# A change to a kernel

A Trainium2 kernel in raw Bass. Each change is traced through the code before it is run; then its result is given, and at the end why.

## The inputs

From the reference program:

~~~python
kernel_name = 'mk_audio_tower_d2_tok_aud1d768_r4_823f70'
~~~

The reference program's inputs, by name, type and shape:

~~~text
x: float32 [16, 40000]
L0_tok_mel_filters: float32 [40, 51]
L0_tok_dct: float32 [13, 40]
L0_tok_w_proj: float32 [13, 192]
L0_tok_b_proj: float32 [192]
L0_attn_w_qkv: float32 [192, 576]
L0_attn_w_proj: float32 [192, 192]
L0_attn_b_proj: float32 [192]
L0_ffn_Wr: float32 [192, 8]
L0_ffn_br: float32 [8]
L0_ffn_Wgu: float32 [8, 192, 384]
L0_ffn_bgu: float32 [8, 384]
L0_ffn_Wd: float32 [8, 192, 192]
L0_ffn_bd: float32 [8, 192]
L1_attn_w_qkv: float32 [576, 192]
L1_attn_b_qkv: float32 [576]
L1_attn_w_proj: float32 [192, 192]
L1_attn_b_proj: float32 [192]
L1_attn_projection: float32 [64, 16]
L1_ffn_router_w: float32 [16, 192]
L1_ffn_w1: float32 [192, 3072]
L1_ffn_w2: float32 [3072, 192]
~~~

## The kernel

This version passes the check below. Parts that the changes do not touch are left out, as marked.

~~~python
from contextlib import ExitStack
import numpy as np
import concourse.bass as bass
from concourse import mybir
F32 = mybir.dt.float32
ALU = mybir.AluOpType
ACT = mybir.ActivationFunctionType
AX = mybir.AxisListType
B = 16
P = 125
N = 2 * P
G = 2 * B
C = 192
HEADS = 12
DH = C // HEADS
VW = DH + 1
FRAME = 100
BINS = FRAME // 2 + 1
MELS = 40
MFCC = 13
TOPK = 100
# ... lines 22 to 24 left out
T1 = 24
# ... lines 26 to 29 left out
ALPHA = 1.702
LIMIT = 7.0
BIG = 3.0e38
# ... lines 33 to 38 stand in the diff
        self.eng, self.sem, self.k = eng, sem, 0
    def start(self):
        self.eng.sem_clear(self.sem)
        self.k = 0
    def mark(self, ins):
        self.k += 1
        ins.then_inc(self.sem, 1)
    def wait(self):
        self.eng.wait_ge(self.sem, self.k)
    def link(self, ins):
        self.mark(ins)
        self.wait()
def ge(eng, sem, value):
    if isinstance(value, int) and value <= 0:
        return
    eng.wait_ge(sem, value)
def batches(eng, body):
    body(0, 0, True, False)
    body(1, 1, False, False)
    with eng.Fori(2, B - 2, 2) as i:
        body(i, 0, False, False)
# ... lines 60 to 65 stand in the diff
            return ctx.enter_context(nc.sbuf_tensor(name, shape, F32))
# ... lines 67 to 83 stand in the diff
            sizes = {k: x for k, x in zip(names, shape[1:])}
            return v.rearrange(f"p ({' '.join(names)}) -> p {' '.join(names)}", **sizes)
# ... lines 86 to 91 stand in the diff
        lge = own([MELS, 2, CH])
        mf = own([MFCC, 2, CH])
        st6 = sb("st6", [P, 2, 6])
        mvb = sb("mvb", [P, 2, 2])
        hb = sb("hb", [P, 2, C])
        carrier = sb("carrier", [128, 4])
        mv = [sb(f"mv{i}", [P, G, 2]) for i in range(4)]
        std = sb("std", [P, G, 1])
        rstd = [sb(f"rstd{i}", [P, G, 1]) for i in range(4)]
# ... lines 101 to 115 stand in the diff
        lg = sb("lg", [P, 2, 16])
        rep = sb("rep", [P, 2, 16])
        r8 = sb("r8", [P, 2, 8])
        t8 = sb("t8", [P, 2, 8])
        dl = sb("dl", [P, 2, 16])
        el = sb("el", [P, 2, 16])
        em = sb("em", [P, 2, 16])
        den = sb("den", [P, 2, 1])
        rden = sb("rden", [P, 2, 1])
        comb = sb("comb", [P, 2, 16])
        combT = sb("combT", [16, 2, N])
        phase()
        crows = [own([1, E0 * N])]
        cbcs = [own([128, 2, E0, N])]
        cmid = own([128, 2, E0 // 2, N])
        gate = own([128, 2, N])
        tanh = own([128, 2, N])
        up = own([128, 2, N])
        gc = own([128, 2, N])
        act = own([128, 2, N])
# ... lines 136 to 143 stand in the diff
        phase()
        qT = own([128, 2, 2, 2, N])
        bhalf = sb("bhalf", [128, 4])
        qp = own([128, 2 * 3, N])
        kp = own([P, 2, HEADS * M])
        cbd = sb("cbd", [128, HEADS // 2, 2 * VW])
# ... lines 150 to 162 left out
        xt_ps = [sem(f"xt_ps{i}") for i in range(4)]
        xt_set = [sem(f"xt_set{i}") for i in range(4)]
        qk_ps, qk_set = sem("qk_ps"), sem("qk_set")
# ... lines 166 to 172 stand in the diff
        ot_ps = [sem("ot_psA"), sem("ot_psC")]
        ot_set = [sem("ot_setA"), sem("ot_setC")]
        proj_ps = [sem("proj_psA"), sem("proj_psC")]
        h_set = {k: sem("h_set_" + k) for k in "ABCD"}
# ... lines 177 to 195 left out
        ctx_ps, ctx_set = sem("ctx_ps"), sem("ctx_set")
        co_ps = sem("co_ps")
# ... lines 198 to 204 stand in the diff
        }
        n_loads = {k: 16 * len(v) for k, v in LOADS.items()}
# ... lines 207 to 209 left out
            return s if s < E0 else s - E0
        @block.sync
# ... lines 212 to 217 stand in the diff
        def _(pool):
            pool.memset(ones[:], 1.0)
            pool.memset(c_log[:], EPS_LOG)
            pool.memset(c_ln[:], EPS_LN)
            pool.memset(vaug[:], 1.0)
            pool.memset(cbd[:], 0.0)
            pool.memset(lg[:], -BIG)
            pool.memset(carrier[0:1, 1:4], 0.0)
            pool.memset(t8[:], -BIG).then_inc(consts_set, 1)
            def spread(m, b, p):
# ... lines 228 to 230 left out
                pool.tensor_tensor(carrier[0:1, 1:2], carrier[0:1, 2:3], carrier[0:1, 2:3], ALU.add)
# ... lines 232 to 241 left out
            for m in (0, 1):
                def body(b, p, first, last, m=m):
                    if first:
                        spread(m, 0, 0)
                    if not last:
                        spread(m, b + 1, 1 - p)
                batches(pool, body)
        @block.tensor
        def _(pe):
            ident = w["ident"]
# ... lines 252 to 264 left out
            def x_transpose(ph, b, p):
                pe.wait_ge(xn_set[ph], b + 1)
                transposes(xn[:, p, :, :], bank[0]).then_inc(xt_ps[ph], 1)
# ... lines 268 to 309 left out
            def a_qk(b, p):
                pe.wait_ge(xt_set[0], b + 1)
# ... lines 312 to 354 stand in the diff
                transposes(o_sb[:].rearrange("p g a d -> p g (a d)"), dst).then_inc(ot_ps[k], 1)
            def project(k, b, dst, wp, bp, hs):
# ... lines 357 to 361 left out
                    ins = two_k(o, lambda t, r: oT[0:r, t, half * P:half * P + P],
                                lambda t, r: wp[0:r, t, :], start=False)
# ... lines 364 to 400 stand in the diff
                pe.wait_ge(xt_set[MO[m]["ph"]], b + 1)
                E = MO[m]["E"]
# ... lines 403 to 405 left out
            def comb_transpose(m, b, p):
                pe.wait_ge(comb_set[m], b + 1)
                E = MO[m]["E"]
                for half in (0, 1):
                    ins = pe.transpose(bank[4][0:E, 64 + half * P:64 + half * P + P],
                                       comb[:, half, 0:E], ident[0:P, 0:P])
# ... lines 412 to 419 left out
                    tiles = [w["d_1"][:, :, 128 * t:128 * t + 128] for t in (2 * s, 2 * s + 1)]
# ... lines 421 to 443 left out
            def moe(m):
# ... lines 445 to 448 left out
                def body(b, p, first, last):
                    if first:
                        x_transpose(ph, 0, 0)
                        route(m, 0, 0)
                        comb_transpose(m, 0, 0)
                    for s in range(12):
                        m_up(m, b, p, s)
                        if s >= 2:
                            m_down(m, b, p, s - 2)
                        elif not first:
                            m_down(m, b - 1, 1 - p, 10 + s)
                        if not last:
                            if s == 4:
                                x_transpose(ph, b + 1, 1 - p)
                            if s == 5:
                                route(m, b + 1, 1 - p)
                            if s == 8:
                                comb_transpose(m, b + 1, 1 - p)
# ... lines 467 to 472 left out
            def c_qk(b, p):
                pe.wait_ge(xt_set[2], b + 1)
                ge(pe, cq_set, 4 * b)
                for i in (0, 1):
                    for tile, (_, cols) in enumerate(KT):
                        at = i * C + 128 * tile
# ... lines 479 to 486 left out
            def c_qp(b, p):
                pe.wait_ge(cq_set, 4 * b + 4)
                for u in range(3):
                    ge(pe, f_set, 7 * b + u - 1)
                    for i in (0, 1):
                        pair = 2 * u + i
# ... lines 493 to 516 left out
            def c_out(b, p):
                pe.wait_ge(ctx_set, b + 1)
                ge(pe, o_set[1], b)
                for half in (0, 1):
                    for t in range(HEADS // 2):
                        at = (half * HEADS + 2 * t) * VW
# ... lines 523 to 551 left out
        def _(sc):
            sc.wait_ge(consts_set, 1)
            for c in range(NCH + 1):
# ... lines 555 to 561 left out
                if c >= 1:
# ... lines 563 to 565 left out
                    sc.activation(lge[:, k % 2, :], bank[4][0:MELS, 0:CH], ACT.Ln,
                                  bias=c_log[0:MELS, :]).then_inc(log_set, 1)
            def norm_std(ph):
                sc.wait_ge(stat_set[ph], B)
                sc.activation(std[:], mv[ph][:, :, 1:2], ACT.Sqrt, bias=c_ln[0:P, :]).then_inc(std_set[ph], 1)
            def x_copy(ph, b, p, users):
                sc.wait_ge(xt_ps[ph], b + 1)
                for s, v in users:
                    ge(sc, s, v)
                sc.copy(xT[:, p, 0, :], bank[0][:, 0:N])
                sc.copy(xT[0:C - 128, p, 1, :], bank[0][0:C - 128, N:2 * N]).then_inc(xt_set[ph], 1)
            def o_copy(k, b, src):
                sc.wait_ge(ot_ps[k], b + 1)
                ge(sc, proj_ps[k], b)
                sc.copy(oT[:, 0, :], src[:, 0:N])
                sc.copy(oT[0:C - 128, 1, :], src[0:C - 128, N:2 * N]).then_inc(ot_set[k], 1)
            norm_std(0)
            def a_qk(b, p):
# ... lines 584 to 591 stand in the diff
                for half in (0, 1):
# ... lines 593 to 637 stand in the diff
                sc.wait_ge(ct_ps[m], b + 1)
                ge(sc, row_set[m], 16 * (b - 1))
                if m == 0:
                    ge(sc, down_ps[0], 12 * (b - 1))
                sc.copy(combT[0:E, p, :], bank[4][0:E, 64:64 + N]).then_inc(ct_set[m], 1)
# ... lines 643 to 645 left out
            def store(b, p):
                sc.wait_ge(h_set["D"], b + 1)
                sc.dma_start(out[b], osb[:, p, :, :]).then_inc(stored[p], 16)
            def r_exp(m, b):
                E = MO[m]["E"]
                sc.wait_ge(dl_set[m], b + 1)
                sc.activation(el[:, :, 0:E], dl[:, :, 0:E], ACT.Exp).then_inc(el_set[m], 1)
            def moe(m):
                ph = MO[m]["ph"]
                norm_std(ph)
                def body(b, p, first, last):
                    if first:
                        x_copy(ph, 0, 0, [])
                        r_exp(m, 0)
                        ct_copy(m, 0, 0)
                    for s in range(12):
                        if m == 0:
                            sc.wait_ge(gate_set, 12 * b + s + 1)
                            ge(sc, act_set, 12 * b + s - 1)
                            sc.activation(tanh[:, s % 2, :], gate[:, s % 2, :], ACT.Tanh,
                                          scale=ALPHA / 2).then_inc(tanh_set, 1)
                        else:
                            sc.wait_ge(up_ps[1], 12 * b + s + 1)
                            ge(sc, hid_set[1], 12 * b + s - 1)
                            sc.activation(gl[:, s % 2, :, :].rearrange("p i n -> p (i n)"),
                                          bank[1 + s % 3][:, 0:2 * N],
                                          ACT.Gelu_apprx_tanh).then_inc(gelu_set, 1)
                        if m == 1 and s == 5 and not first:
                            store(b - 1, 1 - p)
                        if not last:
                            if s == 4:
                                x_copy(ph, b + 1, 1 - p, [(up_ps[m], 12 * b)])
                            if s == 6:
                                r_exp(m, b + 1)
                            if s == 8:
                                ct_copy(m, b + 1, 1 - p)
# ... lines 682 to 684 left out
            def c_qk(b, p):
                sc.wait_ge(cq_ps, b + 1)
                ge(sc, f_ps, 7 * (b - 1))
                for i in (0, 1):
                    for tile, (_, rows) in enumerate(KT):
                        sc.activation(qT[0:rows, p, i, tile, :],
                                      bank[1 + i][0:rows, tile * N:(tile + 1) * N], ACT.Identity,
                                      bias=bhalf[0:rows, 2 * i + tile:2 * i + tile + 1],
                                      scale=float(DH) ** -0.25).then_inc(cq_set, 1)
# ... lines 694 to 714 left out
            for p in (0, 1):
                sc.wait_ge(stored[p], 8 * B)
        @block.vector
        def _(dv):
# ... lines 719 to 721 left out
            dv.tensor_scalar(bhalf[:], w["c_bqk"][:], float(DH) ** -0.25, None, ALU.mult).then_inc(bhalf_set, 1)
            dv.tensor_scalar(bup1[:], w["b_bu"][:], 1.0, None, ALU.add).then_inc(bup1_set, 1)
            dv.tensor_scalar(bd2[:], w["b_bd"][:], 2.0, None, ALU.mult).then_inc(bd2_set, 1)
            stats = Chain(dv, stat_step)
            def carry():
                dv.memset(carrier[0:1, 0:1], 0.0)
            def statistics(ph, b):
                for half in (0, 1):
                    stats.mark(dv.bn_stats(st6[:, half, :], hb[:, half, :]))
                stats.wait()
                for half in (0, 1):
                    stats.mark(dv.bn_aggr(mvb[:, half, :], st6[:, half, :]))
                stats.wait()
                dv.tensor_copy(mv[ph][:, bass.ds(2 * b, 2), :], mvb[:]).then_inc(stat_set[ph], 1)
            def norm_rstd(ph):
                dv.wait_ge(std_set[ph], 1)
                dv.reciprocal(rstd[ph][:], std[:]).then_inc(rstd_set[ph], 1)
                dv.wait_ge(rstd_set[ph], 1)
            def normalise(ph, b, p):
                ge(dv, xt_ps[ph], b - 1)
                for half in (0, 1):
                    g = 2 * b + half
                    ins = dv.tensor_scalar(xn[:, p, half, :], h[:, g, :], mv[ph][:, g, 0:1],
                                           rstd[ph][:, g, :], ALU.subtract, ALU.mult)
                ins.then_inc(xn_set[ph], 1)
            def residual(ph, b, acc, ready, value, hs):
                stats.start()
                dv.wait_ge(ready, value)
                hv = h[:, bass.ds(2 * b, 2), :].rearrange("p g c -> p (g c)")
                hn = hb[:].rearrange("p g c -> p (g c)")
                ins = dv.tensor_tensor(hn, hv, acc[0:P, 0:2 * C], ALU.add)
                stats.link(ins)
                dv.tensor_copy(hv, hn).then_inc(hs, 1)
                statistics(ph, b)
            for c in range(NCH + 1):
# ... lines 757 to 760 left out
                if c >= 1:
                    k = c - 1
                    dv.wait_ge(tok_ps, k + 1)
                    for j in (0, 1):
                        stats.start()
                        stats.link(dv.tensor_copy(hb[:].rearrange("p g c -> p (g c)"), bank[6 + j][0:P, 0:2 * C]))
# ... lines 767 to 800 stand in the diff
                dv.wait_ge(ready, value)
                ge(dv, ot_ps[k], b)
                v = src[0:P, 0:2 * HEADS * VW].rearrange("p (g a w) -> p (g a) w", g=2, a=HEADS)
                dv.reciprocal(rsum[:].rearrange("p g a o -> p (g a) o"), v[:, :, DH:VW]).then_inc(rsum_set[k], 1)
                dv.wait_ge(rsum_set[k], b + 1)
# ... lines 806 to 824 stand in the diff
                E = MO[m]["E"]
                steps.start()
                dv.wait_ge(lg_ps[m], b + 1)
                steps.link(dv.tensor_copy(lg[:, :, 0:E],
                                          bank[4][0:P, 0:2 * E].rearrange("p (g e) -> p g e", g=2)))
                for half in (0, 1):
                    steps.mark(dv.max(r8[:, half, :], lg[:, half, 0:E]))
                steps.wait()
                if m == 0:
                    steps.link(dv.tensor_copy(t8[:, :, 0:2], r8[:, :, 0:2]))
                best = t8 if m == 0 else r8
                dv.tensor_tensor(dl[:, :, 0:E], lg[:, :, 0:E], r8[:, :, 0:1].to_broadcast([P, 2, E]),
                                 ALU.subtract).then_inc(dl_set[m], 1)
                for half in (0, 1):
                    steps.mark(dv.match_replace(rep[:, half, 0:16], best[:, half, :], lg[:, half, 0:16], BIG))
                steps.wait()
# ... lines 841 to 848 left out
                dv.tensor_tensor(comb[:, :, 0:E], em[:, :, 0:E],
                                 rden[:].to_broadcast([P, 2, E]), ALU.mult).then_inc(comb_set[m], 1)
            def m0_first(b, p, s):
# ... lines 852 to 856 left out
                dv.tensor_scalar(gate[:, s % 2, :], U[:, 0:N], w["b_bg"][:, s:s + 1], LIMIT,
                                 ALU.add, ALU.min).then_inc(gate_set, 1)
                ge(dv, hid_set[0], 12 * b + s - 1)
                dv.tensor_scalar(up[:, s % 2, :], U[:, N:2 * N], bup1[:, s:s + 1], LIMIT + 1.0,
                                 ALU.add, ALU.min).then_inc(u_set, 1)
# ... lines 862 to 865 left out
                dv.tensor_tensor(gc[:, s % 2, :], gate[:, s % 2, :], c, ALU.mult).then_inc(gc_set, 1)
            def m0_second(b, p, s):
                dv.wait_ge(tanh_set, 12 * b + s + 1)
                dv.wait_ge(gc_set, 12 * b + s + 1)
                dv.scalar_tensor_tensor(act[:, s % 2, :], tanh[:, s % 2, :], 1.0, gc[:, s % 2, :],
                                        ALU.add, ALU.mult).then_inc(act_set, 1)
# ... lines 872 to 874 left out
                dv.scalar_tensor_tensor(hid[:, s % 2, 0, :], up[:, s % 2, :], 1.0 - LIMIT,
                                        act[:, s % 2, :], ALU.max, ALU.mult).then_inc(hid_set[0], 1)
            def m1_hidden(b, p, s):
# ... lines 878 to 885 left out
                dv.tensor_tensor(hid[:, s % 2, :, :], gl[:, s % 2, :, :], c, ALU.mult).then_inc(hid_set[1], 1)
            def finish(m, b, p):
# ... lines 888 to 890 left out
                else:
                    dv.wait_ge(down_ps[1], 12 * b + 12)
                    ge(dv, stored[p], 8 * (b - p))
                    dv.tensor_tensor(osb[:, p, :, :].rearrange("p g c -> p (g c)"),
                                     h[:, bass.ds(2 * b, 2), :].rearrange("p g c -> p (g c)"),
                                     D[0:P, 0:2 * C], ALU.add).then_inc(h_set["D"], 1)
            def moe(m):
# ... lines 898 to 900 left out
                def body(b, p, first, last):
                    if first:
                        normalise(ph, 0, 0)
                        router(m, 0, 0, steps)
                    for s in range(12):
                        if m == 0:
                            m0_first(b, p, s)
                            if s >= 1:
                                m0_second(b, p, s - 1)
                            elif not first:
                                m0_second(b - 1, 1 - p, 11)
                        else:
                            m1_hidden(b, p, s)
                        if s == 3 and not first:
                            finish(m, b - 1, 1 - p)
                        if not last:
                            if s == 3:
                                normalise(ph, b + 1, 1 - p)
                            if s == 6:
                                router(m, b + 1, 1 - p, steps)
# ... lines 921 to 937 left out
            def c_kfeatures(b, p):
                for half in (0, 1):
                    for tile, at, n in ((0, 0, 512), (1, 512, 256)):
                        u = 3 + 2 * half + tile
                        dv.wait_ge(f_ps, 7 * b + u + 1)
                        feature(kp[:, half, at:at + n], feat_bank(p, u)[0:P, 0:n]).then_inc(f_set, 1)
# ... lines 944 to 973 left out
def _moe_order():
    e = np.arange(E0)[:, None] * C
    return np.concatenate([(e + np.arange(128)).ravel(), (e + np.arange(128, C)).ravel()])
def kernel(x, L0_tok_mel_filters, L0_tok_dct, L0_tok_w_proj, L0_tok_b_proj, L0_attn_w_qkv,
# ... lines 978 to 983 left out
    x = np.asarray(x)
    a["frames"] = x.reshape(G, P, 160)[:, :, :FRAME].transpose(2, 0, 1).reshape(FRAME, B * N)
    a["dre"], a["dim"] = _dft()
    a["melT"] = np.asarray(L0_tok_mel_filters).T
    a["dctT"] = np.asarray(L0_tok_dct).T
# ... lines 989 to 994 stand in the diff
    a["a_qk"] = _pack(z.reshape(C, -1)).reshape(128, 2, 3, 2, 128)
    a["a_v"] = _pack(wqkv[:, 2 * C:])
    a["a_p"] = _pack(np.asarray(L0_attn_w_proj))
    a["a_bp"] = np.asarray(L0_attn_b_proj)[None]
    order = _moe_order()
    wgu = np.asarray(L0_ffn_Wgu).transpose(1, 0, 2)
    bgu = np.asarray(L0_ffn_bgu)
    a["b_r"] = _pack(np.asarray(L0_ffn_Wr))
    a["b_br"] = np.asarray(L0_ffn_br)[None]
# ... lines 1004 to 1007 left out
    a["b_d"] = np.asarray(L0_ffn_Wd).reshape(E0 * C, C)[order].reshape(T0, 128, C).transpose(1, 0, 2)
# ... lines 1009 to 1036 left out
~~~

## The check

Each version is built for the chip and then run in the instruction-level simulator with its race detector on. The run must end, and the outputs must be finite and agree with the reference within bounds. A version can fail by a data race, a semaphore race, a deadlock, NaN or inf, wrong values, a read of memory that it has not written, or a refusal by the build. The simulator fills memory that was never written with NaN and refuses most reads of bytes that still belong to an earlier tile.

## Change 1, to the kernel above

~~~diff
--- before.py
+++ after.py
@@ -33,6 +33,15 @@
 CH = 2 * N
 NCH = B * N // CH
 ROUNDS = (TOPK + 7) // 8
+WINDOW = 16
+AIM = TOPK - WINDOW // 2 - 0.5
+GUESS = 0.2833 / 2.7
+SLOPE = 1.0 / (2.7 * 193.2)
+FAR = 4096.0
+UH = 4
+UT = 2 * UH
+UNITS = 3 * B
+UB = 6
 KT = [(0, 128), (1, C - 128)]
 class Chain:
     def __init__(self, eng, sem):
@@ -60,6 +69,26 @@
         body(i + 1, 1, False, False)
     body(B - 2, 0, False, False)
     body(B - 1, 1, False, True)
+def unit(b, g, p, k):
+    n = g - k
+    bb, gg, pp = b + n // 3, n % 3, (p + n // 3) % 2
+    if isinstance(bb, int) and not 0 <= bb < B:
+        return None
+    return bb, gg, pp, 3 * bb + gg, 3 * pp + gg
+def periods(eng, body):
+    for b in (0, 1):
+        for g in range(3):
+            body(b, g, b)
+    with eng.Fori(2, B - 2, 2) as i:
+        for p in (0, 1):
+            for g in range(3):
+                body(i + p, g, p)
+    for b in (B - 2, B - 1, B):
+        for g in range(3):
+            body(b, g, b % 2)
+    body(B + 1, 0, (B + 1) % 2)
+def has(b):
+    return not isinstance(b, int) or 0 <= b < B
 def build(nc, d, out):
     with ExitStack() as ctx:
         def sb(name, shape):
@@ -67,17 +96,20 @@
         def sem(name):
             return ctx.enter_context(nc.semaphore(name))
         bank = [ctx.enter_context(nc.psum_tensor(f"bank{i}", [128, 512], F32)) for i in range(8)]
-        w = {name: sb("w_" + name, list(ap.shape)) for name, ap in d.items() if name != "frames"}
+        pair = sb("pair", [128, 8 * N])
+        w = {name: sb("w_" + name, list(ap.shape)) for name, ap in d.items()
+             if name not in ("frames", "d_1", "d_2")}
         h = sb("h", [P, G, C])
-        arena = sb("arena", [128, 12 * 1000])
+        arena = sb("arena", [128, UB * UT * (N + 1)])
+        late = sb("late", [128, 2 * 128 * T1 + T1 * C])
         at = [0]
         def phase():
             at[0] = 0
-        def own(shape):
+        def own(shape, area=arena):
             n = int(np.prod(shape[1:]))
             at[0] += n
-            assert at[0] <= arena.shape[1]
-            v = arena[0:shape[0], at[0] - n:at[0]]
+            assert at[0] <= area.shape[1], (at[0], area.shape)
+            v = area[0:shape[0], at[0] - n:at[0]]
             names = "abcde"[:len(shape) - 1]
             if len(names) == 1:
                 return v
@@ -86,6 +118,9 @@
         ones = sb("ones", [1, 128])
         c_log = sb("c_log", [128, 1])
         c_ln = sb("c_ln", [128, 1])
+        phase()
+        w["d_1"] = own([128, 2, 128 * T1], late)
+        w["d_2"] = own([128, T1, C], late)
         phase()
         frames = own([FRAME, B * N])
         sq = own([BINS, 2, 2, CH])
@@ -101,15 +136,37 @@
         xn = sb("xn", [P, 2, 2, C])
         xT = sb("xT", [128, 2, 2, N])
         phase()
-        qk = own([128, 2, 3, 2, N])
+        s_sb = own([P, UB, UT, N + 1])
+        phase()
+        qk = own([128, 2, 3, 2, N + 1], late)
+        work = own([P, 2, N], late)
+        e_sb = own([P, 2, 2, N], late)
+        p_sb = own([P, 2, 2, N], late)
+        pT = own([P, 2, 2, N], late)
+        rowmax = own([P, UB, UT], late)
+        nmx = own([P, UB, UT], late)
+        thr = own([P, UB, UT], late)
+        t_lo = own([P, UB, UT], late)
+        y_lo = own([P, UB, UT], late)
+        t_hi = own([P, UB, UT], late)
+        y_hi = own([P, UB, UT], late)
+        above = own([P, UB, UT], late)
+        signs = own([P, 3, UT], late)
+        tiny = own([P, 4, UT], late)
+        rank = own([P, 2, UT], late)
+        m16 = own([P, 2, 16], late)
+        m8 = own([P, 8], late)
+        k1 = own([P, 2], late)
+        kth = own([P, 2, 2], late)
+        kfull = own([P, UT], late)
+        fast = own([P, 1], late)
+        bad = own([P, 1], late)
+        badf = own([1, 1], late)
+        junk = own([P, UT * N // 2], late).bitcast(mybir.dt.bfloat16).rearrange("p (t n) -> p t n", t=UT)
+        side = ctx.enter_context(nc.sbuf_tensor("side", [P, 2, UT], mybir.dt.int32))
+        badi = ctx.enter_context(nc.sbuf_tensor("badi", [1, 1], mybir.dt.int32))
+        mk = pair[0:P, :].bitcast(mybir.dt.bfloat16).rearrange("p (m t n) -> p m t n", m=2, t=UT)
         vaug = sb("vaug", [P, 2, 2, HEADS, VW])
-        s_sb = own([P, 2, 2, N])
-        work = own([P, 2, N])
-        m8 = sb("m8", [P, 2, 2, 8])
-        nmx = sb("nmx", [P, 2, 2, 1])
-        e_sb = own([P, 2, 2, N])
-        p_sb = own([P, 2, 2, N])
-        pT = own([P, 2, 2, N])
         rsum = sb("rsum", [P, 2, HEADS, 1])
         o_sb = sb("o_sb", [P, 2, HEADS, DH])
         oT = sb("oT", [128, 2, N])
@@ -136,8 +193,8 @@
         phase()
         crows.append(own([1, E1 * N]))
         cbcs.append(own([128, 2, E1, N]))
-        hid = sb("hid", [128, 2, 2, N])
-        gl = sb("gl", [128, 2, 2, N])
+        hid, gl = (pair[:, 4 * N * i:4 * N * (i + 1)].rearrange("p (a i n) -> p a i n", a=2, i=2)
+                   for i in (0, 1))
         osb = sb("osb", [P, 2, 2, C])
         bd2 = sb("bd2", [E0, C])
         bup1 = sb("bup1", [128, T0])
@@ -166,7 +223,11 @@
         v_ps, v_set = sem("v_ps"), sem("v_set")
         s_ps, s_set = sem("s_ps"), sem("s_set")
         top_step = sem("top_step")
-        nmx_set, e_set, p_set = sem("nmx_set"), sem("e_set"), sem("p_set")
+        thr_set = [sem(f"thr_set{i}") for i in range(4)]
+        signs_set = [sem(f"signs_set{i}") for i in range(3)]
+        bad_set, bad_ps, bad_read = sem("bad_set"), sem("bad_ps"), sem("bad_read")
+        full_step = sem("full_step")
+        e_set, p_set = sem("e_set"), sem("p_set")
         pt_ps, pt_set, pv_ps = sem("pt_ps"), sem("pt_set"), sem("pv_ps")
         rsum_set = [sem("rsum_setA"), sem("rsum_setC")]
         o_set = [sem("o_setA"), sem("o_setC")]
@@ -198,7 +259,7 @@
         block = ctx.enter_context(nc.Block())
         LOADS = {
             "tok": ["dre", "dim", "melT", "dctT", "wtok", "btok"],
-            "a": ["ident", "a_qk", "a_v", "a_p", "a_bp"],
+            "a": ["iota", "ident", "a_qk", "a_v", "a_p", "a_bp"],
             "b": ["b_r", "b_br", "b_g", "b_u", "b_bg", "b_bu", "b_d", "b_bd"],
             "c": ["c_qk", "c_bqk", "c_v", "c_bv", "c_bd", "c_p", "c_bp"],
             "d": ["d_r", "d_1", "d_2"],
@@ -212,6 +273,8 @@
         def _(sp):
             sp.dma_start(frames, d["frames"]).then_inc(loaded["tok"], 16)
             for k in ("tok", "a", "b", "c", "d"):
+                if k == "d":
+                    sp.wait_ge(h_set["A"], B)
                 for name in LOADS[k]:
                     sp.dma_start(w[name][:], d[name]).then_inc(loaded[k], 16)
         @block.gpsimd
@@ -312,43 +375,58 @@
                 for j in range(3):
                     if j != 1:
                         ge(pe, qk_set, 3 * b + j - (j == 2))
+                    elif not isinstance(b, int) or b > 0:
+                        pe.wait_ge(v_set, b)
                     for i in (0, 1):
                         ins = two_k(bank[1 - j % 2][:, i * N:(i + 1) * N],
                                     lambda t, r: w["a_qk"][0:r, t, j, i, :],
                                     lambda t, r: xT[0:r, p, t, :])
                     ins.then_inc(qk_ps, 1)
             def a_v(b, p):
-                pe.wait_ge(qk_set, 3 * b + 2)
+                pe.wait_ge(qk_set, 3 * b + 3)
                 token_major(bank[0], b, p, w["a_v"], C).then_inc(v_ps, 1)
-            def a_scores(b, p, s):
-                pe.wait_ge(qk_set, 3 * b + s // 4 + 1)
-                ge(pe, s_set, 12 * b + s - 1)
-                r = 32 * (s % 4)
-                for half in (0, 1):
-                    ins = pe.matmul(bank[2 + s % 2][0:P, half * N:(half + 1) * N],
-                                    qk[r:r + DH, p, s // 4, 0, half * P:half * P + P],
-                                    qk[r:r + DH, p, s // 4, 1, :], start=True, stop=True)
-                ins.then_inc(s_ps, 1)
-            def a_pt(b, p, s):
-                pe.wait_ge(p_set, 12 * b + s + 1)
-                ge(pe, pt_set, 12 * b + s)
+            def a_scores(u):
+                b, g, p, n, _ = u
+                if g == 0:
+                    pe.wait_ge(qk_set, 3 * b + 3)
+                for s in range(UH):
+                    ge(pe, s_set, UH * n + s - 1)
+                    if s == 0:
+                        ge(pe, bad_read, n - 3)
+                    r = 32 * s
+                    for half in (0, 1):
+                        ins = pe.matmul(bank[2 + s % 2][0:P, half * (N + 1):(half + 1) * (N + 1)],
+                                        qk[r:r + DH, p, g, 0, half * P:half * P + P],
+                                        qk[r:r + DH, p, g, 1, :], start=True, stop=True)
+                    ins.then_inc(s_ps, 1)
+            def a_flag(n):
+                pe.wait_ge(bad_set, n + 1)
+                ge(pe, bad_read, n)
+                if not isinstance(n, int) or n + 3 < UNITS:
+                    pe.wait_ge(s_set, UH * (n + 3) + 3)
+                pe.transpose(bank[2][0:1, 0:P], bad[:], ident[0:P, 0:P]).then_inc(bad_ps, 1)
+            def a_pt(u, s):
+                n = u[3]
+                pe.wait_ge(p_set, UH * n + s + 1)
+                ge(pe, pt_set, UH * n + s)
                 for kh in (0, 1):
                     for half in (0, 1):
                         ins = pe.transpose(
                             bank[4][0:P, kh * N + half * P:kh * N + half * P + P],
                             p_sb[:, s % 2, half, kh * P:kh * P + P], ident[0:P, 0:P])
                 ins.then_inc(pt_ps, 1)
-            def a_pv(b, p, s):
-                pe.wait_ge(pt_set, 12 * b + s + 1)
-                if s == 0:
+            def a_pv(u, s):
+                b, g, p, n, _ = u
+                pe.wait_ge(pt_set, UH * n + s + 1)
+                if g == 0 and s == 0:
                     pe.wait_ge(v_set, b + 1)
                     ge(pe, o_set[0], b)
                 for half in (0, 1):
-                    at = (half * HEADS + s) * VW
+                    at = (half * HEADS + UH * g + s) * VW
                     for kh in (0, 1):
                         ins = pe.matmul(bank[5][0:P, at:at + VW],
                                         pT[:, s % 2, kh, half * P:half * P + P],
-                                        vaug[:, p, kh, s, :], start=kh == 0, stop=kh == 1)
+                                        vaug[:, p, kh, UH * g + s, :], start=kh == 0, stop=kh == 1)
                 ins.then_inc(pv_ps, 1)
             def o_transpose(k, b, dst):
                 pe.wait_ge(o_set[k], b + 1)
@@ -364,37 +442,36 @@
                 ins.then_inc(proj_ps[k], 1)
             def a_proj(b):
                 project(0, b, bank[7], w["a_p"], w["a_bp"][:], h_set["A"])
-            def a_body(b, p, first, last):
-                if first:
-                    x_transpose(0, 0, 0)
-                    a_qk(0, 0)
-                    a_v(0, 0)
-                for s in range(HEADS):
-                    a_scores(b, p, s)
-                    if s >= 1:
-                        a_pt(b, p, s - 1)
-                    elif not first:
-                        a_pt(b - 1, 1 - p, HEADS - 1)
-                    if s >= 2:
-                        a_pv(b, p, s - 2)
-                    elif not first:
-                        a_pv(b - 1, 1 - p, HEADS - 2 + s)
-                    if s == 3 and not first:
-                        o_transpose(0, b - 1, bank[6])
-                    if s == 4 and not first:
-                        a_proj(b - 1)
-                    if not last:
-                        if s == 7:
-                            pe.wait_ge(v_set, b + 1)
-                            x_transpose(0, b + 1, 1 - p)
-                        if s == 8:
-                            a_qk(b + 1, 1 - p)
-                        if s == 9:
-                            a_v(b + 1, 1 - p)
-            batches(pe, a_body)
-            a_pt(B - 1, 1, HEADS - 1)
-            a_pv(B - 1, 1, HEADS - 2)
-            a_pv(B - 1, 1, HEADS - 1)
+            x_transpose(0, 0, 0)
+            a_qk(0, 0)
+            def a_period(b, g, p):
+                new, old, last = unit(b, g, p, 0), unit(b, g, p, 4), unit(b, g, p, 5)
+                for s in range(UH):
+                    if s == UH - 1:
+                        if new:
+                            a_scores(new)
+                        if unit(b, g, p, 3):
+                            a_flag(3 * b + g - 3)
+                    if old:
+                        a_pt(old, s)
+                    if s == 0 and last:
+                        a_pv(last, UH - 1)
+                    if s > 0 and old:
+                        a_pv(old, s - 1)
+                    if g == 1 and s == 2 and has(b - 2):
+                        o_transpose(0, b - 2, bank[6])
+                    if g == 2 and s == 1 and has(b + 1):
+                        pe.wait_ge(v_set, b + 1)
+                        x_transpose(0, b + 1, 1 - p)
+                if g == 1:
+                    if has(b):
+                        a_v(b, p)
+                    if has(b - 2):
+                        a_proj(b - 2)
+                if g == 2 and has(b + 1):
+                    a_qk(b + 1, 1 - p)
+            periods(pe, a_period)
+            a_pv(unit(B + 1, 0, 1, 4), UH - 1)
             o_transpose(0, B - 1, bank[6])
             a_proj(B - 1)
             def route(m, b, p):
@@ -584,8 +661,9 @@
                 for j in range(3):
                     sc.wait_ge(qk_ps, 3 * b + j + 1)
                     ge(sc, s_ps, 12 * (b - 1))
-                    sc.copy(qk[:, p, j, :, :].rearrange("q i n -> q (i n)"),
-                            bank[1 - j % 2][:, 0:2 * N]).then_inc(qk_set, 1)
+                    sc.copy(qk[:, p, j, 0, 0:N], bank[1 - j % 2][:, 0:N])
+                    sc.activation(qk[:, p, j, 1, 0:N], bank[1 - j % 2][:, N:2 * N], ACT.Copy,
+                                  accum_out=qk[:, p, j, 1, N:N + 1]).then_inc(qk_set, 1)
             def a_v(b, p):
                 sc.wait_ge(v_ps, b + 1)
                 ge(sc, pv_ps, 12 * (b - 1))
@@ -593,45 +671,65 @@
                     ins = sc.copy(vaug[:, p, half, :, 0:DH],
                                   bank[0][0:P, half * C:(half + 1) * C].rearrange("p (a d) -> p a d", a=HEADS))
                 ins.then_inc(v_set, 1)
-            def a_s(b, s):
-                sc.wait_ge(s_ps, 12 * b + s + 1)
-                ge(sc, p_set, 12 * b + s - 1)
-                sc.copy(s_sb[:, s % 2, :, :].rearrange("p g n -> p (g n)"),
-                        bank[2 + s % 2][0:P, 0:2 * N]).then_inc(s_set, 1)
-            def a_pt(b, s):
-                sc.wait_ge(pt_ps, 12 * b + s + 1)
-                ge(sc, pv_ps, 12 * b + s - 1)
+            def a_s(u):
+                n, ub = u[3:]
+                ge(sc, p_set, UH * (n - 5))
+                for s in range(UH):
+                    sc.wait_ge(s_ps, UH * n + s + 1)
+                    sc.copy(s_sb[:, ub, 2 * s:2 * s + 2, :].rearrange("p t n -> p (t n)"),
+                            bank[2 + s % 2][0:P, 0:2 * (N + 1)]).then_inc(s_set, 1)
+            def a_count(u, k):
+                n, ub = u[3:]
+                sc.wait_ge(thr_set[k], n + 1)
+                ge(sc, thr_set[k + 1], n)
+                before = n + 2 if k == 2 else n
+                ge(sc, signs_set[(k + 1) % 3], min(before, UNITS) if isinstance(n, int) else before)
+                for t in range(UT):
+                    ins = sc.activation(junk[:, t, :], s_sb[:, ub, t, 0:N], ACT.Sign,
+                                        bias=thr[:, ub, t:t + 1], scale=-1.0,
+                                        accum_out=signs[:, k, t:t + 1])
+                ins.then_inc(signs_set[k], 1)
+            def a_pt(u, s):
+                n = u[3]
+                sc.wait_ge(pt_ps, UH * n + s + 1)
+                ge(sc, pv_ps, UH * n + s - 1)
                 sc.copy(pT[:, s % 2, :, :].rearrange("p g n -> p (g n)"),
                         bank[4][0:P, 0:2 * N]).then_inc(pt_set, 1)
-            def a_exp(b, s):
-                sc.wait_ge(nmx_set, 12 * b + s + 1)
-                for half in (0, 1):
-                    ins = sc.activation(e_sb[:, s % 2, half, :], s_sb[:, s % 2, half, :], ACT.Exp,
-                                        bias=nmx[:, s % 2, half, :], scale=float(DH) ** -0.5)
+            def a_exp(u, s):
+                n, ub = u[3:]
+                ge(sc, p_set, UH * n + s - 1)
+                for half in (0, 1):
+                    t = 2 * s + half
+                    ins = sc.activation(e_sb[:, s % 2, half, :], s_sb[:, ub, t, 0:N], ACT.Exp,
+                                        bias=nmx[:, ub, t:t + 1], scale=float(DH) ** -0.5)
                 ins.then_inc(e_set, 1)
-            def a_body(b, p, first, last):
-                if first:
-                    x_copy(0, 0, 0, [])
-                    a_qk(0, 0)
-                    a_v(0, 0)
-                for s in range(HEADS):
-                    a_s(b, s)
-                    if s >= 1:
-                        a_pt(b, s - 1)
-                    elif not first:
-                        a_pt(b - 1, HEADS - 1)
-                    a_exp(b, s)
-                    if s == 3 and not first:
-                        o_copy(0, b - 1, bank[6])
-                    if not last:
-                        if s == 7:
-                            x_copy(0, b + 1, 1 - p, [(v_ps, b)])
-                        if s == 8:
-                            a_qk(b + 1, 1 - p)
-                        if s == 9:
-                            a_v(b + 1, 1 - p)
-            batches(sc, a_body)
-            a_pt(B - 1, HEADS - 1)
+            x_copy(0, 0, 0, [])
+            a_qk(0, 0)
+            def a_period(b, g, p):
+                old, last = unit(b, g, p, 4), unit(b, g, p, 5)
+                for s in range(UH):
+                    if old:
+                        a_exp(old, s)
+                    if s < 3:
+                        if unit(b, g, p, 3 - s):
+                            a_count(unit(b, g, p, 3 - s), 2 - s)
+                    elif unit(b, g, p, 0):
+                        a_s(unit(b, g, p, 0))
+                    if s == 0 and last:
+                        a_pt(last, UH - 1)
+                    if s > 0 and old:
+                        a_pt(old, s - 1)
+                    if g == 2 and s == 1 and has(b + 1):
+                        x_copy(0, b + 1, 1 - p, [(v_ps, b)])
+                if g == 1:
+                    if has(b - 2):
+                        o_copy(0, b - 2, bank[6])
+                    if has(b):
+                        a_v(b, p)
+                if g == 2 and has(b + 1):
+                    a_qk(b + 1, 1 - p)
+            periods(sc, a_period)
+            a_pt(unit(B + 1, 0, 1, 4), UH - 1)
             o_copy(0, B - 1, bank[6])
             def ct_copy(m, b, p):
                 E = MO[m]["E"]
@@ -767,34 +865,123 @@
                         dv.tensor_copy(h[:, 4 * k + 2 * j:4 * k + 2 * j + 2, :], hb[:]).then_inc(tok_set, 1)
                         statistics(0, 2 * k + j)
             norm_rstd(0)
-            top = Chain(dv, top_step)
+            flag = dv.alloc_register("flag")
+            top, full = Chain(dv, top_step), Chain(dv, full_step)
             scale = float(DH) ** -0.5
-            def top_k(b, s):
-                dv.wait_ge(s_set, 12 * b + s + 1)
-                ge(dv, p_set, 12 * b + s - 1)
+            def a_start(u):
+                n, ub = u[3:]
+                dv.wait_ge(s_set, UH * (n + 1))
                 carry()
                 top.start()
-                src = [s_sb[:, s % 2, half, :] for half in (0, 1)]
-                for r in range(ROUNDS):
-                    for half in (0, 1):
-                        top.mark(dv.max(m8[:, s % 2, half, :], src[half] if r == 0 else work[:, half, :]))
-                    top.wait()
-                    if r == 0:
-                        ge(dv, e_set, 12 * b + s - 1)
-                        dv.tensor_scalar(nmx[:, s % 2, :, :], m8[:, s % 2, :, 0:1], -scale, None,
-                                         ALU.mult).then_inc(nmx_set, 1)
-                    if r < ROUNDS - 1:
-                        for half in (0, 1):
-                            top.mark(dv.match_replace(work[:, half, :], m8[:, s % 2, half, :],
-                                                      src[half] if r == 0 else work[:, half, :], -BIG))
-                        top.wait()
-            def mask(b, s):
-                dv.wait_ge(e_set, 12 * b + s + 1)
-                ge(dv, pt_ps, 12 * b + s - 1)
-                kth = (TOPK - 1) % 8
-                for half in (0, 1):
-                    ins = dv.scalar_tensor_tensor(p_sb[:, s % 2, half, :], s_sb[:, s % 2, half, :],
-                                                  m8[:, s % 2, half, kth:kth + 1], e_sb[:, s % 2, half, :],
+                top.link(dv.tensor_reduce(rowmax[:, ub, :], s_sb[:, ub, :, 0:N], AX.X, ALU.max))
+                way, mx = tiny[:, 0, :], rowmax[:, ub, :]
+                top.mark(dv.tensor_scalar(nmx[:, ub, :], mx, -scale, None, ALU.mult))
+                top.mark(dv.memset(y_lo[:, ub, :], FAR))
+                top.mark(dv.memset(y_hi[:, ub, :], -FAR))
+                top.link(dv.scalar_tensor_tensor(way, s_sb[:, ub, :, N], -1.0 / N, mx, ALU.mult, ALU.add))
+                top.link(dv.scalar_tensor_tensor(thr[:, ub, :], way, GUESS - 1.0, mx, ALU.mult, ALU.add))
+                top.mark(dv.scalar_tensor_tensor(t_lo[:, ub, :], way, -FAR * SLOPE, thr[:, ub, :],
+                                                 ALU.mult, ALU.add))
+                top.wait()
+                dv.scalar_tensor_tensor(t_hi[:, ub, :], way, FAR * SLOPE, thr[:, ub, :],
+                                        ALU.mult, ALU.add).then_inc(thr_set[0], 1)
+            def a_step(u, k):
+                n, ub = u[3:]
+                dv.wait_ge(signs_set[k], n + 1)
+                started = n + k + 1
+                ge(dv, thr_set[0], min(started, UNITS) if isinstance(n, int) else started)
+                if k < 2:
+                    ge(dv, thr_set[k + 2], n)
+                carry()
+                top.start()
+                y, a, c, t = tiny[:, 0, :], tiny[:, 1, :], tiny[:, 2, :], thr[:, ub, :]
+                middle = N - 2 * AIM
+                top.mark(dv.tensor_scalar(side[:, 0, :], signs[:, k, :], middle, None, ALU.is_lt))
+                top.mark(dv.tensor_scalar(side[:, 1, :], signs[:, k, :], middle, None, ALU.is_ge))
+                top.link(dv.tensor_scalar(y, signs[:, k, :], -1.0, middle, ALU.mult, ALU.add))
+                for i, (tt, yy) in enumerate(((t_lo, y_lo), (t_hi, y_hi))):
+                    top.mark(dv.copy_predicated(tt[:, ub, :], side[:, i, :], t))
+                    top.mark(dv.copy_predicated(yy[:, ub, :], side[:, i, :], y))
+                top.wait()
+                top.mark(dv.tensor_tensor(c, y_lo[:, ub, :], y_hi[:, ub, :], ALU.subtract))
+                top.link(dv.tensor_tensor(a, t_hi[:, ub, :], t_lo[:, ub, :], ALU.subtract))
+                top.mark(dv.tensor_tensor(a, a, y, ALU.mult))
+                top.link(dv.reciprocal(tiny[:, 3, :], c))
+                top.link(dv.tensor_tensor(a, a, tiny[:, 3, :], ALU.mult))
+                dv.tensor_tensor(t, t, a, ALU.add).then_inc(thr_set[k + 1], 1)
+            def a_above(u):
+                n, ub = u[3:]
+                m = n_par(u)
+                dv.wait_ge(thr_set[3], n + 1)
+                carry()
+                top.start()
+                for t in range(UT):
+                    top.mark(dv.tensor_scalar(mk[:, m, t, :], s_sb[:, ub, t, 0:N], thr[:, ub, t:t + 1],
+                                              None, ALU.is_ge, ALU.add, accum_out=above[:, ub, t:t + 1]))
+                top.wait()
+                top.link(dv.tensor_scalar(rank[:, m, :], above[:, ub, :], -1.0, TOPK - 1.0, ALU.mult, ALU.add))
+                mid = (WINDOW - 1) / 2.0
+                top.link(dv.tensor_scalar(tiny[:, 0, :], rank[:, m, :], -mid, None, ALU.add))
+                top.link(dv.tensor_tensor(tiny[:, 1, :], tiny[:, 0, :], tiny[:, 0, :], ALU.mult))
+                dv.tensor_reduce(bad[:], tiny[:, 1, :], AX.X, ALU.max).then_inc(bad_set, 1)
+            def n_par(u):
+                return (u[1] + u[2]) % 2
+            def a_full(u):
+                b, g, p, n, ub = u
+                dv.wait_ge(bad_ps, n + 1)
+                carry()
+                full.start()
+                full.mark(dv.memset(kfull[:], 0.0))
+                full.mark(dv.memset(fast[:], 1.0))
+                full.link(dv.tensor_reduce(badf[:], bank[2][0:1, 0:P], AX.X, ALU.max))
+                dv.tensor_scalar(badi[:], badf[:], (WINDOW / 2) ** 2, None, ALU.is_ge).then_inc(bad_read, 1)
+                dv.wait_ge(bad_read, n + 1)
+                carry()
+                dv.reg_load(flag, badi[0:1, 0:1])
+                with dv.If_ne(flag, 0):
+                    with dv.Fori(0, UT) as t:
+                        full.start()
+                        full.link(dv.tensor_copy(work[:, 0, :], s_sb[:, ub, bass.ds(t, 1), 0:N]))
+                        for r in range(ROUNDS):
+                            full.link(dv.max(m8[:], work[:, 0, :]))
+                            if r < ROUNDS - 1:
+                                full.link(dv.match_replace(work[:, 0, :], m8[:], work[:, 0, :], -BIG))
+                        at = (TOPK - 1) % 8
+                        full.link(dv.tensor_copy(kfull[:, bass.ds(t, 1)], m8[:, at:at + 1]))
+                    full.start()
+                    full.link(dv.memset(fast[:], 0.0))
+            def a_top(u, s):
+                n, ub = u[3:]
+                m = n_par(u)
+                top.start()
+                for half in (0, 1):
+                    t = 2 * s + half
+                    top.mark(dv.scalar_tensor_tensor(work[:, half, :], mk[:, m, t, :], -BIG,
+                                                     s_sb[:, ub, t, 0:N], ALU.mult, ALU.add))
+                top.wait()
+                for half in (0, 1):
+                    top.mark(dv.max(m16[:, half, 0:8], work[:, half, :]))
+                top.wait()
+                for half in (0, 1):
+                    top.mark(dv.match_replace(work[:, half, :], m16[:, half, 0:8], work[:, half, :], -BIG))
+                top.wait()
+                for half in (0, 1):
+                    top.mark(dv.max(m16[:, half, 8:16], work[:, half, :]))
+                top.wait()
+                for half in (0, 1):
+                    t = 2 * s + half
+                    top.mark(dv.scalar_tensor_tensor(tiny[:, 2 * half:2 * half + 2, :].rearrange("p a t -> p (a t)"),
+                                                     w["iota"][:], rank[:, m, t:t + 1], m16[:, half, :],
+                                                     ALU.is_equal, ALU.mult, accum_out=k1[:, half:half + 1]))
+                top.wait()
+                top.link(dv.scalar_tensor_tensor(kth[:, s % 2, :], k1[:], fast[:, 0:1],
+                                                 kfull[:, 2 * s:2 * s + 2], ALU.mult, ALU.add))
+                dv.wait_ge(e_set, UH * n + s + 1)
+                ge(dv, pt_ps, UH * n + s - 1)
+                for half in (0, 1):
+                    t = 2 * s + half
+                    ins = dv.scalar_tensor_tensor(p_sb[:, s % 2, half, :], s_sb[:, ub, t, 0:N],
+                                                  kth[:, s % 2, half:half + 1], e_sb[:, s % 2, half, :],
                                                   ALU.is_ge, ALU.mult)
                 ins.then_inc(p_set, 1)
             def divide(k, b, src, ready, value):
@@ -806,19 +993,27 @@
                 dv.tensor_tensor(o_sb[:].rearrange("p g a d -> p (g a) d"), v[:, :, 0:DH],
                                  rsum[:].rearrange("p g a o -> p (g a) o").to_broadcast([P, 2 * HEADS, DH]),
                                  ALU.mult).then_inc(o_set[k], 1)
-            def a_body(b, p, first, last):
-                if first:
-                    normalise(0, 0, 0)
-                for s in range(HEADS):
-                    top_k(b, s)
-                    mask(b, s)
-                    if s == 1 and not first:
-                        divide(0, b - 1, bank[5], pv_ps, 12 * b)
-                    if s == 5 and not first:
-                        residual(1, b - 1, bank[7], proj_ps[0], b, h_set["A"])
-                    if s == 5 and not last:
+            normalise(0, 0, 0)
+            def a_period(b, g, p):
+                old = unit(b, g, p, 4)
+                if old:
+                    a_full(old)
+                for s in range(UH):
+                    if old:
+                        a_top(old, s)
+                    if s == 0 and unit(b, g, p, 1):
+                        a_start(unit(b, g, p, 1))
+                    if s >= 1 and unit(b, g, p, 4 - s):
+                        a_step(unit(b, g, p, 4 - s), 3 - s)
+                    if s == 1 and unit(b, g, p, 3):
+                        a_above(unit(b, g, p, 3))
+                    if g == 1 and s == 1 and has(b - 2):
+                        divide(0, b - 2, bank[5], pv_ps, 12 * (b - 1))
+                    if g == 2 and s == 1 and has(b - 2):
+                        residual(1, b - 2, bank[7], proj_ps[0], b - 1, h_set["A"])
+                    if g == 0 and s == 2 and has(b + 1):
                         normalise(0, b + 1, 1 - p)
-            batches(dv, a_body)
+            periods(dv, a_period)
             divide(0, B - 1, bank[5], pv_ps, 12 * B)
             residual(1, B - 1, bank[7], proj_ps[0], B, h_set["A"])
             def router(m, b, p, steps):
@@ -989,6 +1184,7 @@
     a["wtok"] = np.asarray(L0_tok_w_proj)
     a["btok"] = np.asarray(L0_tok_b_proj)[None]
     a["ident"] = np.eye(128, dtype=np.float32)
+    a["iota"] = np.tile(np.arange(16, dtype=np.float32), (P, 1))
     wqkv = np.asarray(L0_attn_w_qkv)
     z = np.zeros((C, 3, 2, 4, 32), np.float32)
     z[..., :DH] = wqkv[:, :2 * C].reshape(C, 2, 3, 4, DH).transpose(0, 2, 1, 3, 4)
~~~

### Trace

**Step 1. Inventory, in diff order.**
- Constants: WINDOW 16, AIM 91.5, UH 4 heads per unit, UT 8 score rows per unit, UNITS 48, UB 6 slots.
- `unit`, `periods`, `has`: a skewed schedule. Period t = 3b+g handles units t-k.
- SBUF: `pair`; `arena` 12000 to 12048 floats; `late` for d_1, d_2 and the attention scratch; `own` gains `area`.
- Attention buffers: `qk` one column wider, `s_sb` with 6 slots, thresholds, `signs`, `tiny`, `mk` bf16 over `pair`, int32 `side` and `badi`.
- `hid`, `gl` move into `pair`.
- Semaphores: `thr_set`x4, `signs_set`x3, `bad_*`, `full_step`; `nmx_set` removed. Load list gains `iota`; group "d" waits on `h_set["A"]`.
- PE: v_set wait for qk, scores 251 wide, `a_flag` into bank 2, new period body.
- ACT: K copy with accumulated sum, `a_count`, new order.
- DVE: `a_start`, `a_step`, `a_above`, `a_full`, `a_top`. Host: `iota`.

**Step 2. Space.** Late needs 2·3072+24·192 = 10752 floats for d_1 and d_2. The scratch adds 3012 (`qk`)+500+1000+1000+1000 = 6512, eight 48-float tables to 6896, small ones to 7025, `junk` 1000 to 8025. It fits. `s_sb` is 6·8·251 = 12048, exactly the arena. `pair` has 2000 floats, equal to old `hid`+`gl`, and 4000 bf16 = 2·8·250 for `mk`. Net growth is a few hundred bytes per partition; the full total cannot be formed from the printed lines.

**Step 3. Do d_1/d_2 DMAs overwrite live scratch?** `sp.wait_ge(h_set["A"], B)` needs the sixteenth residual. That residual waited for `proj_ps` 16, behind the last `pv_ps`, and the DVE has consumed `signs_set[2]` at 48. Every late reader and writer is behind it; the statistics after it use `st6` and `mvb`. Group "c" is issued before the wait, so nothing in A waits on SP. Closed.

**Step 4. Schedule indices.** `unit(b,0,p,4)`: n=-4, n//3=-2, gg=2, so (b-2,2). For g=1 it is (b-1,0). Slot 3·pp+gg is the unit number modulo 6. Fori runs i=2..12, then 14, 15, 16, then (17,0), whose k=4 unit is (15,2), number 47. The last `a_pv(...,3)` follows it. All 48 units are complete.

**Step 5. QK and V banks.** `a_qk(b+1)`: j=0 to bank 1 after qk_set 3(b+1); j=1 to bank 0 after v_set b+1 and after xt_set; j=2 to bank 1 after qk_set 3(b+1)+1. `a_v` writes bank 0 after qk_set 3b+3, so after ACT read j=1. `x_transpose` follows v_set b+1. ACT overwrites `qk[p]` after s_ps reaches 12(b-1) for its argument: batch b-2's scores are finished. `xT` is guarded by v_ps. No overlap.

**Step 6. Scores.** Output is 2·251 = 502 fp32, inside a 512-column bank. The right operand `qk[...,1,:]` includes column N, written by `accum_out=qk[:, p, j, 1, N:N+1]`; column N of i=0 is unwritten but never read. Row tiles r=0 and r=64 both use bank 2; the Trainium skill's PSUM page warns that different row tiles writing one bank collide. s=2 waits s_set 4n+1, after ACT copied s=0, and so after the matmul. Safe.

**Step 7. Bank 2 shared with the flag.** Period t: scores(t), then `a_flag(t-3)` waits s_set 4t+3, both bank-2 copies. DVE reads it in `a_full(t-3)` in period t+1 and increments `bad_read` to t-2. scores(t+1) s=0 waits bad_read ≥ t-2. Ordered both ways. At the tail n=45 has no new scores, and bad_read ≥ 45 covers the previous read. `bad` is rewritten by `a_above(n)` after `a_full(n-1)` waited bad_ps n.

**Step 8. `s_sb` reuse and nmx.** `a_s` for n waits p_set 4(n-5): unit n-6 is fully masked. `a_exp` has no nmx wait, but ACT already waited thr_set[0] ≥ n+1, issued after nmx's mark was waited on. Written first.

**Step 9. Junk and signs on ACT.** Per-period order is k=2 (t-3), k=1 (t-2), k=0 (t-1). k=2 waits signs_set[0] ≥ n+2, which is the t-2 unit in the preceding period. Trip t=3: unit 0 waits for 2; unit 1 counted in period 2. End t=50: unit 47, min gives 48; the previous junk writer is k=1 of unit 47, covered because thr_set[2]=48 came after signs_set[1]=48. k=1 and k=0 wait for n from their predecessors. `signs[k]` overwrite waits thr_set[k+1] ≥ n, after its reader.

**Step 10. DVE hazards on `tiny`.** The Trainium skill says DRAIN does not make a same-engine read-after-write safe. Start: reduce linked, `way` linked, thr linked, t_lo waited. t_hi then signals thr_set[0]; a_step waits thr_set[0] ≥ n+k+1, the latest start. In a_step `a*y` is marked and the reciprocal link waits both; the update of t reads a linked `a`. `top.start()` always finds its earlier increments waited for. a_top links each stage. No gap.

**Step 11. Deadlock, g=1 period of b'.** PE s=0: pt(old,0), pv(last,3), needing ACT's a_pt(last,3) at its s=0. PE s=1: pt(old,1), then pv((b'-1),0) waits o_set b'-1, from divide(b'-2) at DVE s=1, which waits pv_ps 12(b'-1), already met at PE s=0. DVE's a_step k=2 needs ACT's s=0 count. ACT s=2 needs thr_set[0] from DVE s=0; ACT s=3 a_s needs PE scores, issued before PE's s=3 pt. a_flag needs a_above from DVE s=1. x_transpose in g=2 needs normalise from g=0 and v_set from g=1. Progress holds.

**Step 12. Arithmetic.** Sign sum = N-2·above; y = 2(above-AIM); below-middle sums go to lo. The update interpolates correctly for either side. rank = 99-above; 7.5²=56.25 passes, 8.5²=72.25 trips the ≥64 flag. `mk*-BIG+s` leaves unmasked s exact; m16[rank] is the 100th value. On failure k1 is finite, fast=0, and 13 rounds give index 3 of the last eight. The result is the exact threshold either way.

**Step 13. Operands.** `iota` sits in load group "a"; PE reads `ident` from that group and its scores precede a_top through s_set; PE's own load wait is left out. Copy-predicated masks are int32, `reg_load` reads int32 after a wait on bad_read. All paired SBUF inputs start at partition 0. PSUM inputs are single. A `tensor_copy` from [P,1,N] to `work[:,0,:]` [P,N] has equal counts but unequal rank; the Trainium skill does not say whether a builder minds. The same goes for the accumulate form of `tensor_scalar` with a bf16 main output; its accumulator is fp32.

**Step 14. `mk` against `hid`/`gl`.** `mk[m]` parity equals unit parity; a_above(t-3) and a_top(t-4) use different halves. MoE writes to `pair` come after phase A on DVE, and ACT's `gl` far later. Phase B's arena writers follow comb/normalise from DVE after A.

**Step 15. Weighing.** No ordering, value or liveness fault was found. The riskiest new access is the flag in bank 2, closed by `ge(pe, bad_read, n - 3)` with the s_set wait in `a_flag`. What remains is builder acceptance of the rank mismatch and the accumulate forms, and the unseen SBUF total. The forecast is a pass.

Verdict before the run: it passes the check (chance of passing: 79 in 100).

### Result

The version passed the check.

## Why change 1 passed

A near version failed with a data race:

~~~text
RaceCondition: Single-core race (core 0)
WRITE(late) without proper synchronization with prior op WRITE(late) which is DVE instruction #269, but this WRITE is only synchronized with DVE instructions through #268.
[cut]
~~~

From that version to this one:

~~~diff
--- before.py
+++ after.py
@@ -971,5 +971,5 @@
                 for half in (0, 1):
                     t = 2 * s + half
-                    top.mark(dv.scalar_tensor_tensor(tiny[:, 0:2, :].rearrange("p a t -> p (a t)"),
+                    top.mark(dv.scalar_tensor_tensor(tiny[:, 2 * half:2 * half + 2, :].rearrange("p a t -> p (a t)"),
                                                      w["iota"][:], rank[:, m, t:t + 1], m16[:, half, :],
                                                      ALU.is_equal, ALU.mult, accum_out=k1[:, half:half + 1]))
@@ -978,5 +978,4 @@
                                                  kfull[:, 2 * s:2 * s + 2], ALU.mult, ALU.add))
                 dv.wait_ge(e_set, UH * n + s + 1)
-                carry()
                 ge(dv, pt_ps, UH * n + s - 1)
                 for half in (0, 1):
~~~

The easiest place to break is the rank selection in `a_top`. Its two `scalar_tensor_tensor` instructions are only marked, and `top.wait()` comes after both. Each must write a full main output of 16 values that nobody needs, besides the wanted `k1[:, half:half + 1]`.

The near version sent both outputs to `tiny[:, 0:2, :]`. Two DVE writes to the same bytes of `late` then had no wait between them. The message fits: a WRITE after DVE instruction #269, "only synchronized with DVE instructions through #268". #269 is likely the half 0 instruction, and the refused write the half 1 one; the message names neither.

This version writes `tiny[:, 2 * half:2 * half + 2, :]`. `tiny` is `[P, 4, UT]`, so half 0 takes rows 0 and 1, half 1 rows 2 and 3, 16 floats each. The accumulator columns differ too, and `top.wait()` stands before the next stage.

The deciding rule comes from the message: DVE program order alone does not order two writes to the same bytes. The removed `carry()` writes `carrier`, not `late`, so it does not explain the message.

On a chip. No chip run of this version is shown, and a pass in the simulator leaves that open.

The trace in hindsight. The forecast was right. The deciding step was 10, and it only half closes the real risk. "a_top links each stage" orders one stage after another, but the pair inside the rank stage is marked together. The split into rows 0–1 and 2–3 of `tiny` is what separates them, and the trace never looked at it. Step 15 ranked the bank 2 flag as the riskiest access instead. The counts hold on recount: 8025 floats of late scratch, 12048 in the arena, 502 score columns, last unit 47, 13 rounds with index 3. The pass settles step 13's doubts about the `tensor_copy` ranks and the bf16 accumulate form, and step 2's unformed total. Step 13 on the PE's load wait and step 14 on phase B's arena writers leaned on left-out lines.

To carry over. When two DVE instructions issued before one shared wait each carry an accumulator output, check that their unwanted main outputs go to disjoint bytes, as well as the accumulators.
